# A change to a kernel

A Trainium2 kernel in raw Bass. Each change is traced through the code before it is run; then its result is given, and at the end why.

## The inputs

From the reference program:

~~~python
kernel_name = 'mk_prb_d1_jaxref_r8_bd2c1e'
~~~

The reference program's inputs, by name, type and shape:

~~~text
L0_attn_resid_stream: float32 [8, 256, 128]
L0_attn_attn_mask: int32 [2, 256]
L0_attn_W_q: float32 [16, 128, 64]
L0_attn_W_k: float32 [16, 128, 64]
L0_attn_W_v: float32 [16, 128, 64]
L0_attn_W_o: float32 [16, 64, 128]
L0_attn_b_q: float32 [16, 64]
L0_attn_b_k: float32 [16, 64]
L0_attn_b_v: float32 [16, 64]
L0_attn_b_o: float32 [128]
L0_attn_ln_w: float32 [128]
L0_attn_ln_b: float32 [128]
L0_ffn_W1: float32 [512, 128]
L0_ffn_b1: float32 [512]
L0_ffn_W2: float32 [128, 512]
L0_ffn_b2: float32 [128]
~~~

## The kernel

This version passes the check below. Parts that the changes do not touch are left out, as marked.

~~~python
import numpy as np
import concourse.bass as bass
from concourse import mybir
from contextlib import ExitStack
F32 = mybir.dt.float32
F32R = mybir.dt.float32r
ACT = mybir.ActivationFunctionType
ALU = mybir.AluOpType
AX = mybir.AxisListType
P = 128
B, S, D = 8, 256, 128
H, E = 16, 64
FF = 512
EPS = 1e-5
PAIRS = H // 2
TILES = S // P
NT = B * TILES
# ... lines 18 to 37 stand in the diff
    out = []
    for b in range(-1, B + 1):
        n = 0
        for i in range(PAIRS):
            for kind, index, off in UNITS[i]:
                if 0 <= b + off < B:
                    out.append((b, i, kind, index, b + off, n % 2))
                n += 1
    return out
ALL = all_units()
WHERE = {(u[2], u[3], u[4]): n for n, u in enumerate(ALL)}
# ... lines 49 to 53 left out
def same_bank_before(n):
    return next((m for m in range(n - 1, -1, -1) if ALL[m][5] == ALL[n][5]), None)
COPIES_PER_BATCH = {w: sum(COPIER[k] == w for u in UNITS for k, _, _ in u) for w in ("act", "dve")}
def attention_ffn_kernel(nc, resid, attn_mask, w_q, w_k, w_v, w_o, b_q, b_k, b_v, b_o, ln_w, ln_b,
                         w1, b1, w2, b2, out):
    ctx = ExitStack()
    with ctx:
        def sb(name, shape, dt=F32):
            return ctx.enter_context(nc.sbuf_tensor(name, shape, dt))
        def sem(name):
            return ctx.enter_context(nc.semaphore(name))
        ident = sb("ident", [P, P])
        ones = sb("ones", [P, P])
        tri = sb("tri", [P, 2, P])
        wq_raw = sb("wq_raw", [P, H * E])
        wk_raw = sb("wk_raw", [P, H * E])
        wv_raw = sb("wv_raw", [P, H * E])
        raw = {"q": wq_raw, "k": wk_raw, "v": wv_raw}
        whi = {n: sb(f"w{n}_hi", [P, H * E], F32R) for n in "qkv"}
        wlo = {n: sb(f"w{n}_lo", [P, H * E], F32R) for n in "qkv"}
        wo = sb("wo", [P, PAIRS, D])
        w1_raw = sb("w1_raw", [P, FC, D])
        w2_raw = sb("w2_raw", [D, FF])
        w_abs = sb("w_abs", [P, FF])
        w_below = sb("w_below", [P, FF])
        w1_tern = sb("w1_tern", [P, FC, D])
        w2_tern = sb("w2_tern", [D, FF])
        w1T = sb("w1T", [D, FC, P], F32R)
        w2T = sb("w2T", [P, FC, D])
        abs_sum = sb("abs_sum", [P, 2])
        thr = sb("thr", [P, 2])
        nthr = sb("nthr", [P, 2])
        NVEC = 2 * PAIRS + 2 + FC
        vec_rows = sb("vec_rows", [NVEC, P])
        vecs = sb("vecs", [P, NVEC])
        BQ, BK, LW, LB, B1 = 0, PAIRS, 2 * PAIRS, 2 * PAIRS + 1, 2 * PAIRS + 2
        bv_all = sb("bv_all", [P, H * E])
        bo_all = sb("bo_all", [P, D])
        b2_all = sb("b2_all", [P, D])
# ... lines 93 to 106 stand in the diff
        xnT_lo = sb("xnT_lo", [D, S], F32R)
        x2T = sb("x2T", [D, S])
        x2T_hi = sb("x2T_hi", [D, S], F32R)
        x2T_lo = sb("x2T_lo", [D, S], F32R)
        qT = sb("qT", [P, PAIRS, S])
        kT = sb("kT", [P, PAIRS, S])
        v = sb("v", [P, TILES, H * E])
        hT = sb("hT", [P, FC, S])
        zT = sb("zT", [P, PAIRS, S])
        out_sb = sb("out_sb", [P, TILES, D])
        W = S + P
        prob = sb("prob", [P, NP_BUF, 2, W])
        pT_wide = sb("pT_wide", [P, NPT_BUF, 2, S])
        pT_narrow = sb("pT_narrow", [P, NPT_BUF, 2, P])
        row_max = sb("row_max", [P, NP_BUF, 4])
        neg_max = sb("neg_max", [P, NP_BUF, 4])
        row_sum = sb("row_sum", [P, NP_BUF, 4])
        inv_sum = sb("inv_sum", [P, NP_BUF, 4])
        s_ps = ctx.enter_context(nc.psum_tensor("s_ps", [P, 2, 2, 512], F32))
        ptw_ps = ctx.enter_context(nc.psum_tensor("ptw_ps", [P, 2, S], F32))
        ptn_ps = ctx.enter_context(nc.psum_tensor("ptn_ps", [P, 512], F32))
        m_ps = [ctx.enter_context(nc.psum_tensor(f"m_ps{n}", [P, 512], F32)) for n in range(2)]
        x_in = [sem("x_in0"), sem("x_in1")]
        w_in = {n: sem(f"w{n}_in") for n in "qkv"}
        wo_in = sem("wo_in")
        w12_in = sem("w12_in")
        vec_in = sem("vec_in")
        bias_in = sem("bias_in")
        consts = sem("consts")
        pool_chain = sem("pool_chain")
        dve_chain = sem("dve_chain")
        act_chain = sem("act_chain")
# ... lines 139 to 145 stand in the diff
        abs_total = sem("abs_total")
        tern_ready = sem("tern_ready")
        w1T_ready = sem("w1T_ready")
        w2T_ready = sem("w2T_ready")
        ffn_w_ready = sem("ffn_w_ready")
        res_ready = sem("res_ready")
        norm_ready = sem("norm_ready")
        scores_ready = sem("scores_ready")
        max_ready = sem("max_ready")
        exp_done = sem("exp_done")
        inv_ready = sem("inv_ready")
        prob_ready = sem("prob_ready")
        ptw_ready = sem("ptw_ready")
        ptn_ready = sem("ptn_ready")
        ptw_copied = sem("ptw_copied")
        ptn_copied = sem("ptn_copied")
        units_ready = sem("units_ready")
        act_copied = sem("act_copied")
        dve_copied = sem("dve_copied")
# ... lines 165 to 170 stand in the diff
        out_done = sem("out_done")
        def at(b, rep, value, per_batch):
            return value if isinstance(b, int) else b * per_batch + (value - rep * per_batch)
        def wait(eng, s, b, rep, value, per_batch):
            if value > 0:
                eng.wait_ge(s, at(b, rep, value, per_batch))
        def wait_slot(eng, s, b, rep, slot):
            wait(eng, s, b, rep, PAIRS * rep + slot + 1, PAIRS)
        def wait_unit(eng, b, rep, n):
            wait(eng, units_ready, b, rep, units_done(n), PER_BATCH)
        def wait_copy(eng, b, rep, n):
            who, value = copies_done(n)
            wait(eng, copied[who], b, rep, value, COPIES_PER_BATCH[who])
        def slot_units(rep, i):
            return [(n, u) for n, u in enumerate(ALL) if u[0] == rep and u[1] == i]
        def batches(eng, body):
            for b in range(-1, REGULAR):
                body(b, b)
            with eng.Fori(REGULAR, B - 1) as b:
                body(b, REGULAR)
            body(B - 1, B - 1)
# ... lines 192 to 199 stand in the diff
            x_v = resid.rearrange("b (t p) d -> p (b t) d", p=P)
            sp.dma_start(x_all[:, 0:TILES, :], x_v[:, 0:TILES, :]).then_inc(x_in[0], 16)
# ... lines 202 to 210 stand in the diff
                    return
                wait_copy(sp, b, rep, WHERE["o", 1, rep - 1])
                sp.dma_start(out_v[b - 1], out_sb[:, :, :]).then_inc(out_done, 16)
            batches(sp, body)
            sp.wait_ge(out_done, 16 * B)
        @block.gpsimd
        def _(pool):
# ... lines 218 to 251 stand in the diff
            act.dma_start(vec_rows[BQ:BQ + PAIRS, :], b_q.rearrange("(p two) e -> p (two e)", two=2)).then_inc(vec_in, 16)
            act.dma_start(vec_rows[BK:BK + PAIRS, :], b_k.rearrange("(p two) e -> p (two e)", two=2)).then_inc(vec_in, 16)
# ... lines 254 to 278 stand in the diff
                if kind in "qk":
                    wait_unit(act, b, rep, n)
                    dst, col = (qT, BQ + index) if kind == "q" else (kT, BK + index)
                    nc.scalar.activation(dst[:, index, :], m[:, 0:S], ACT.Identity,
                                         bias=vecs[:, col:col + 1]).then_inc(act_copied, 1)
                elif kind == "f":
                    wait_unit(act, b, rep, n)
                    nc.scalar.activation(hT[:, index, :], m[:, 0:S], ACT.Relu,
                                         bias=vecs[:, B1 + index:B1 + index + 1]).then_inc(act_copied, 1)
                elif kind == "x" and index == "n":
                    wait_unit(act, b, rep, n)
                    nc.scalar.activation(xnT_hi[:, :], m[:, 0:S], ACT.Copy).then_inc(xnhi_ready, 1)
                elif kind == "x":
# ... lines 292 to 328 stand in the diff
                    act.wait_ge(w2T_ready, 1)
# ... lines 330 to 337 stand in the diff
            count = [0]
            def link(ins):
# ... lines 340 to 376 stand in the diff
                                        ALU.subtract).then_inc(w_lo_done, 1)
            def ternary(w, dst, n):
# ... lines 379 to 394 stand in the diff
                    wait(dve, xnhi_ready, b, rep, ub + 1, 1)
                    nc.vector.tensor_tensor(xnT_lo[:, :], m[:, 0:S], xnT_hi[:, :].bitcast(F32), ALU.subtract)\
                        .then_inc(dve_copied, 1)
                elif kind == "x":
                    wait(dve, x2_ready, b, rep, ub + 1, 1)
                    nc.vector.tensor_copy(x2T_hi[:, :], x2T[:, :]).then_inc(x2hi_ready, 1)
                    wait(dve, x2hi_ready, b, rep, ub + 1, 1)
                    nc.vector.tensor_tensor(x2T_lo[:, :], x2T[:, :], x2T_hi[:, :].bitcast(F32), ALU.subtract)\
                        .then_inc(dve_copied, 1)
                elif kind == "z":
                    wait_unit(dve, b, rep, n)
                    nc.vector.tensor_copy(zT[:, index, :], m[:, 0:S]).then_inc(dve_copied, 1)
                elif kind == "o":
                    wait_unit(dve, b, rep, n)
                    if index == 0:
                        wait(dve, out_done, b, rep, 16 * (rep - 1), 16)
                    row = (b - 1) * TILES + index
# ... lines 412 to 456 stand in the diff
            pe.wait_ge(consts, 3)
            pe.wait_ge(vec_in, 16 * 5)
            nc.tensor.transpose(ptn_ps[:, 0:NVEC], vec_rows[:, :], ident[0:NVEC, 0:NVEC]).then_inc(vecs_T, 1)
            def split_product(dst, lhs_hi, lhs_lo, rhs_hi, rhs_lo):
                nc.tensor.matmul(dst, lhs_lo, rhs_hi, start=True, stop=False)
                nc.tensor.matmul(dst, lhs_hi, rhs_lo, start=False, stop=False)
                return nc.tensor.matmul(dst, lhs_hi, rhs_hi, start=False, stop=True)
            def unit(n, u, b, rep):
                _, i, kind, index, ub, bank = u
                m = m_ps[bank]
                before = same_bank_before(n)
                if before is not None:
                    wait_copy(pe, b, rep, before)
# ... lines 470 to 483 stand in the diff
                    nc.tensor.matmul(m[:, 0:S], w1T[:, index, :], xnT_lo[:, :], start=True, stop=False)
                    last = nc.tensor.matmul(m[:, 0:S], w1T[:, index, :], xnT_hi[:, :], start=False, stop=True)
                elif kind == "x":
                    if index == "n":
                        wait(pe, norm_ready, b, rep, ub + 1, 1)
                    src = xn_cur if index == "n" else xh_cur
                    for t in range(TILES):
                        last = nc.tensor.transpose(m[:, t * P:t * P + P], src[:, t, :], ident[:, :])
                elif kind == "o":
                    if rep == 1 and index == 0:
                        pe.wait_ge(wo_in, 16)
                    if index == 0:
                        wait_copy(pe, b, rep, WHERE["f", FC - 1, ub])
                        wait_copy(pe, b, rep, WHERE["z", PAIRS - 1, ub])
                    toks = slice(index * P, index * P + P)
                    for c in range(FC):
                        nc.tensor.matmul(m[:, 0:D], hT[:, c, toks], w2T[:, c, :], start=(c == 0), stop=False)
                    for p in range(PAIRS):
                        last = nc.tensor.matmul(m[:, 0:D], zT[:, p, toks], wo[:, p, :], start=False, stop=(p == PAIRS - 1))
# ... lines 503 to 510 stand in the diff
                        nc.tensor.matmul(m[h * E:h * E + E, 0:S], v[:, 0, cols], pT_wide[:, j, h, :],
                                         start=True, stop=False)
                    for h in range(2):
                        cols = slice((2 * index + h) * E, (2 * index + h) * E + E)
                        last = nc.tensor.matmul(m[h * E:h * E + E, P:S], v[:, 1, cols], pT_narrow[:, j, h, :],
                                                start=False, stop=True)
                last.then_inc(units_ready, 1)
            def scores(b, rep, i):
                wait_copy(pe, b, rep, WHERE["k", i, rep])
                wait_slot(pe, exp_done, b, rep, i - 2)
                for part in range(2):
                    for h in range(2):
                        rows = slice(h * E, h * E + E)
                        bank = s_ps[:, i % 2, h, :]
                        if part == 0:
                            nc.tensor.matmul(bank[:, 0:S], qT[rows, i, P:S], kT[rows, i, :], start=True, stop=True)
                        else:
# ... lines 528 to 559 stand in the diff
                    last.then_inc(w1T_ready, 1)
                    for c in range(FC):
# ... lines 562 to 567 stand in the diff
        "L0_ffn_W1", "L0_ffn_b1", "L0_ffn_W2", "L0_ffn_b2"]
def kernel(**inputs):
    import concourse.bacc as bacc
    from concourse.bass_utils import run_bass_kernel_spmd
    nc = bacc.Bacc("TRN2", target_bir_lowering=False, num_devices=1)
# ... lines 573 to 577 left out
    args.append(nc.dram_tensor("out", (B, S, D), F32, kind="ExternalOutput").ap())
# ... lines 579 to 581 left out
~~~

## The check

Each version is built for the chip and then run in the instruction-level simulator with its race detector on. The run must end, and the outputs must be finite and agree with the reference within bounds. A version can fail by a data race, a semaphore race, a deadlock, NaN or inf, wrong values, a read of memory that it has not written, or a refusal by the build. The simulator fills memory that was never written with NaN and refuses most reads of bytes that still belong to an earlier tile.

## Change 1, to the kernel above

~~~diff
--- before.py
+++ after.py
@@ -18,20 +18,27 @@
 FC = FF // P
 SCALE = E ** -0.5
 MASKED = -3.0e38
-LAG = 2
+LAG_T = 2
+LAG_Z = 3
 NP_BUF = 4
 NPT_BUF = 2
+LN_SLOTS = (0, 1, 2, 3, 5)
 REGULAR = 2
-UNITS = [
-    [("q", 2, 0), ("k", 2, 0), ("v", (0, 1), 0), ("z", 6, -1)],
-    [("q", 3, 0), ("k", 3, 0), ("z", 7, -1)],
-    [("q", 4, 0), ("k", 4, 0), ("o", 0, -1), ("o", 1, -1), ("z", 0, 0)],
-    [("q", 5, 0), ("k", 5, 0), ("v", (1, 0), 0), ("f", 0, 0), ("z", 1, 0)],
-    [("q", 6, 0), ("k", 6, 0), ("v", (1, 1), 0), ("f", 1, 0), ("z", 2, 0)],
-    [("q", 7, 0), ("k", 7, 0), ("f", 2, 0), ("f", 3, 0), ("x", "n", 1), ("x", "h", 1), ("z", 3, 0)],
-    [("q", 0, 1), ("k", 0, 1), ("z", 4, 0)],
-    [("q", 1, 1), ("k", 1, 1), ("v", (0, 0), 1), ("z", 5, 0)],
-]
+def slot_plan(i):
+    pair = (i + 1) % PAIRS
+    late = (i - LAG_Z) % PAIRS
+    ahead = int(i + 1 >= PAIRS)
+    first = {3: [("o", 1, -1)]}.get(i, [])
+    extra = {0: [("v", (0, 0), 0)],
+             1: [("v", (0, 1), 0)],
+             2: [("o", 0, -1)],
+             4: [("v", (1, 0), 0), ("f", 0, 0)],
+             5: [("v", (1, 1), 0), ("f", 1, 0), ("f", 2, 0)],
+             6: [("f", 3, 0), ("x", "n", 1), ("x", "h", 1)]}.get(i, [])
+    return ["scores", ("q", pair, ahead), "turn_wide", ("k", pair, ahead), "turn_narrow",
+            *first, ("z", late, 0 if i >= LAG_Z else -1), *extra]
+PLAN = [slot_plan(i) for i in range(PAIRS)]
+UNITS = [[u for u in steps if not isinstance(u, str)] for steps in PLAN]
 COPIER = {"q": "act", "k": "act", "v": "dve", "f": "act", "x": "dve", "o": "dve", "z": "dve"}
 PER_BATCH = sum(len(u) for u in UNITS)
 def all_units():
@@ -93,14 +100,11 @@
         bias_out = sb("bias_out", [P, D])
         x_all = sb("x_all", [P, NT, D])
         x_res = sb("x_res", [P, NT, D])
-        xn_all = sb("xn_all", [P, NT, D])
-        stats = sb("stats", [P, NT, 6])
-        mv1 = sb("mv1", [P, NT, 2])
-        mv2 = sb("mv2", [P, NT, 2])
-        veps = sb("veps", [P, NT])
-        std = sb("std", [P, NT])
-        r1 = sb("r1", [P, NT])
-        r2 = sb("r2", [P, NT])
+        stats = sb("stats", [P, TILES, 6])
+        mv = [sb(f"mv{n}", [P, TILES, 2]) for n in range(2)]
+        veps = [sb(f"veps{n}", [P, TILES]) for n in range(2)]
+        rstd = [sb(f"rstd{n}", [P, TILES]) for n in range(2)]
+        power = sb("power", [P, TILES])
         xn_cur = sb("xn_cur", [P, TILES, D])
         xh_cur = sb("xh_cur", [P, TILES, D])
         xnT_hi = sb("xnT_hi", [D, S], F32R)
@@ -139,7 +143,10 @@
         w_hi_done = sem("w_hi_done")
         w_lo_done = sem("w_lo_done")
         var_ready = sem("var_ready")
-        std_ready = sem("std_ready")
+        rstd_ready = sem("rstd_ready")
+        stats_done = sem("stats_done")
+        mv_done = sem("mv_done")
+        xn_done = sem("xn_done")
         vecs_T = sem("vecs_T")
         vecs_ready = sem("vecs_ready")
         abs_ready = sem("abs_ready")
@@ -165,6 +172,7 @@
         copied = {"act": act_copied, "dve": dve_copied}
         xnhi_ready = sem("xnhi_ready")
         x2_ready = sem("x2_ready")
+        wv_lo_done = sem("wv_lo_done")
         x2hi_ready = sem("x2hi_ready")
         masked = sem("masked")
         maxed = sem("maxed")
@@ -192,8 +200,8 @@
             body(B, B)
         def has_scores(rep):
             return 0 <= rep < B
-        def has_tail(rep, i):
-            return 0 <= PAIRS * rep + i - LAG < PAIRS * B
+        def has_pair(rep, i):
+            return 0 <= PAIRS * rep + i < PAIRS * B
         block = ctx.enter_context(nc.Block())
         @block.sync
         def _(sp):
@@ -202,9 +210,15 @@
             for n, w in (("q", w_q), ("k", w_k)):
                 sp.dma_start(raw[n][:, :].rearrange("d (h e) -> d h e", h=H),
                              w.rearrange("h d e -> d h e")).then_inc(w_in[n], 16)
+            sp.dma_start(w1_raw[:, :, :], w1.rearrange("(c p) d -> p c d", p=P)).then_inc(w12_in, 16)
+            sp.dma_start(w2_raw[:, :], w2).then_inc(w12_in, 16)
+            sp.dma_start(wv_raw[:, :].rearrange("d (h e) -> d h e", h=H),
+                         w_v.rearrange("h d e -> d h e")).then_inc(w_in["v"], 16)
             sp.dma_start(x_all[:, TILES:NT, :], x_v[:, TILES:NT, :]).then_inc(x_in[1], 16)
+            sp.dma_start(bv_all[:, :], b_v.rearrange("(a h) e -> a (h e)", a=1).broadcast_to([P, H * E])).then_inc(bias_in, 16)
             sp.dma_start(bo_all[:, :], b_o.rearrange("(a d) -> a d", a=1).broadcast_to([P, D])).then_inc(bias_in, 16)
             sp.dma_start(b2_all[:, :], b2.rearrange("(a d) -> a d", a=1).broadcast_to([P, D])).then_inc(bias_in, 16)
+            sp.dma_start(wo[:, :, :], w_o.rearrange("(p two) e d -> (two e) p d", two=2)).then_inc(wo_in, 16)
             out_v = out.rearrange("b (t p) d -> b p t d", p=P)
             def body(b, rep):
                 if not 1 <= rep:
@@ -218,34 +232,46 @@
             nc.gpsimd.memset(ident[:, :], 0.0).then_inc(pool_chain, 1)
             nc.gpsimd.memset(tri[:, :, :], 0.0).then_inc(pool_chain, 1)
             nc.gpsimd.memset(ones[:, :], 1.0).then_inc(consts, 1)
+            nc.gpsimd.memset(power[:, :], -0.5)
             pool.wait_ge(pool_chain, 2)
             nc.gpsimd.affine_select(out=ident[:, :], in_=ident[:, :], compare_op=ALU.not_equal, fill=1.0,
                                     base=0, pattern=[[-1, P]], channel_multiplier=1).then_inc(consts, 1)
             nc.gpsimd.affine_select(out=tri[:, :, :], in_=tri[:, :, :], compare_op=ALU.is_ge, fill=MASKED,
                                     base=0, pattern=[[0, 2], [-1, P]], channel_multiplier=1).then_inc(consts, 1)
-            pool.wait_ge(bias_in, 32)
-            nc.gpsimd.tensor_tensor(bias_out[:, :], bo_all[:, :], b2_all[:, :], ALU.add).then_inc(pool_chain, 1)
-            pool.wait_ge(pool_chain, 3)
-            for s in x_in:
-                pool.wait_ge(s, 16)
-            for t in range(0, NT, TILES):
-                last = nc.gpsimd.tensor_tensor(x_res[:, t:t + TILES, :], x_all[:, t:t + TILES, :],
-                                               bias_out[:, :].unsqueeze(1).broadcast_to([P, TILES, D]), ALU.add)
-            last.then_inc(res_ready, 1)
+            def inverse_root(n, b, rep, lb):
+                wait(pool, var_ready, b, rep, 2 * lb + n + 1, 2)
+                nc.gpsimd.tensor_tensor(rstd[n][:, :], veps[n][:, :], power[:, :], ALU.pow).then_inc(rstd_ready, 1)
             def body(b, rep):
+                if rep == -1:
+                    inverse_root(0, b, rep, 0)
+                    inverse_root(1, b, rep, 0)
+                    pool.wait_ge(w_hi_done, 3)
+                    nc.gpsimd.tensor_tensor(wlo["v"][:, :], raw["v"][:, :], whi["v"][:, :].bitcast(F32),
+                                            ALU.subtract).then_inc(wv_lo_done, 1)
                 for i in range(PAIRS):
-                    if not 0 <= PAIRS * rep + i - 1 < PAIRS * B:
-                        continue
-                    wait_slot(pool, inv_ready, b, rep, i - 1)
-                    j = (i - 1) % NP_BUF
-                    nc.gpsimd.tensor_tensor(prob[:, j, 0, S:W], prob[:, j, 0, S:W],
-                                            inv_sum[:, j, 2:3].broadcast_to([P, P]), ALU.mult)
-                    nc.gpsimd.tensor_scalar(prob[:, j, 1, S:W], prob[:, j, 1, S:W], inv_sum[:, j, 3:4], 0.0,
-                                            ALU.mult, ALU.add)
-                    for h in range(2):
-                        last = nc.gpsimd.tensor_scalar(prob[:, j, h, 0:S], prob[:, j, h, 0:S],
-                                                       inv_sum[:, j, h:h + 1], 0.0, ALU.mult, ALU.add)
-                    last.then_inc(prob_ready, 1)
+                    if has_pair(rep, i - 1):
+                        wait_slot(pool, inv_ready, b, rep, i - 1)
+                        j = (i - 1) % NP_BUF
+                        nc.gpsimd.tensor_tensor(prob[:, j, 0, S:W], prob[:, j, 0, S:W],
+                                                inv_sum[:, j, 2:3].broadcast_to([P, P]), ALU.mult)
+                        nc.gpsimd.tensor_scalar(prob[:, j, 1, S:W], prob[:, j, 1, S:W], inv_sum[:, j, 3:4], 0.0,
+                                                ALU.mult, ALU.add)
+                        for h in range(2):
+                            last = nc.gpsimd.tensor_scalar(prob[:, j, h, 0:S], prob[:, j, h, 0:S],
+                                                           inv_sum[:, j, h:h + 1], 0.0, ALU.mult, ALU.add)
+                        last.then_inc(prob_ready, 1)
+                    if 0 <= rep < B - 1 and i in (LN_SLOTS[1], LN_SLOTS[3]):
+                        inverse_root(LN_SLOTS.index(i) // 2, b, rep, rep + 1)
+                    if rep == 0 and i == 1:
+                        pool.wait_ge(bias_in, 48)
+                        nc.gpsimd.tensor_tensor(bias_out[:, :], bo_all[:, :], b2_all[:, :], ALU.add)\
+                            .then_inc(pool_chain, 1)
+                        pool.wait_ge(pool_chain, 3)
+                        for t in range(0, NT, TILES):
+                            last = nc.gpsimd.tensor_tensor(x_res[:, t:t + TILES, :], x_all[:, t:t + TILES, :],
+                                                           bias_out[:, :].unsqueeze(1).broadcast_to([P, TILES, D]),
+                                                           ALU.add)
+                        last.then_inc(res_ready, 1)
             batches(pool, body)
         @block.scalar
         def _(act):
@@ -254,25 +280,13 @@
             act.dma_start(vec_rows[LW:LW + 1, :], ln_w.rearrange("(a d) -> a d", a=1)).then_inc(vec_in, 16)
             act.dma_start(vec_rows[LB:LB + 1, :], ln_b.rearrange("(a d) -> a d", a=1)).then_inc(vec_in, 16)
             act.dma_start(vec_rows[B1:B1 + FC, :], b1.rearrange("(c p) -> c p", p=P)).then_inc(vec_in, 16)
-            act.dma_start(wv_raw[:, :].rearrange("d (h e) -> d h e", h=H),
-                          w_v.rearrange("h d e -> d h e")).then_inc(w_in["v"], 16)
-            act.dma_start(bv_all[:, :], b_v.rearrange("(a h) e -> a (h e)", a=1).broadcast_to([P, H * E])).then_inc(w_in["v"], 16)
-            act.dma_start(w1_raw[:, :, :], w1.rearrange("(c p) d -> p c d", p=P)).then_inc(w12_in, 16)
-            act.dma_start(w2_raw[:, :], w2).then_inc(w12_in, 16)
-            act.dma_start(wo[:, :, :], w_o.rearrange("(p two) e d -> (two e) p d", two=2)).then_inc(wo_in, 16)
-            def square_root(n, lo, hi):
-                act.wait_ge(var_ready, n)
-                nc.scalar.activation(std[:, lo:hi], veps[:, lo:hi], ACT.Sqrt).then_inc(std_ready, 1)
             def high_part(name):
-                act.wait_ge(w_in[name], 32 if name == "v" else 16)
+                act.wait_ge(w_in[name], 16)
                 nc.scalar.activation(whi[name][:, :], raw[name][:, :], ACT.Copy).then_inc(w_hi_done, 1)
-            square_root(1, 0, TILES)
             high_part("q")
-            square_root(2, 0, TILES)
             act.wait_ge(vecs_T, 1)
             nc.scalar.activation(vecs[:, :], ptn_ps[:, 0:NVEC], ACT.Copy).then_inc(vecs_ready, 1)
             act.wait_ge(vecs_ready, 1)
-            high_part("k")
             def copy_unit(n, u, b, rep):
                 _, _, kind, index, _, bank = u
                 m = m_ps[bank]
@@ -292,37 +306,33 @@
                     wait_unit(act, b, rep, n)
                     nc.scalar.activation(x2T[:, :], m[:, 0:S], ACT.Identity, bias=vecs[:, LB:LB + 1],
                                          scale=vecs[:, LW:LW + 1]).then_inc(x2_ready, 1)
-            def body(b, rep):
-                for i in range(PAIRS):
-                    if has_tail(rep, i):
-                        j = (i - LAG) % NPT_BUF
-                        prev = PAIRS * rep + i - LAG - NPT_BUF
-                        if prev >= 0:
-                            wait_unit(act, b, rep, WHERE["z", prev % PAIRS, prev // PAIRS])
-                        wait_slot(act, ptw_ready, b, rep, i - LAG)
-                        nc.scalar.activation(pT_wide[:, j, :, :], ptw_ps[:, :, :], ACT.Copy).then_inc(ptw_copied, 1)
-                    if rep == -1 and i == 6:
-                        high_part("v")
-                        act.wait_ge(w12_in, 32)
-                        nc.scalar.activation(w_abs[:, :], w1_raw[:, :, :].rearrange("p c d -> p (c d)"), ACT.Abs,
-                                             accum_out=abs_sum[:, 0:1]).then_inc(act_chain, 1)
-                        act.wait_ge(act_chain, 1)
-                        nc.scalar.activation(w_abs[:, :], w2_raw[:, :], ACT.Abs, accum_out=abs_sum[:, 1:2])\
-                            .then_inc(abs_ready, 1)
-                    for n, u in slot_units(rep, i):
-                        copy_unit(n, u, b, rep)
-                    if has_scores(rep):
-                        wait_slot(act, max_ready, b, rep, i)
-                        j = i % NP_BUF
-                        for h in range(2):
-                            nc.scalar.activation(prob[:, j, h, 0:S], s_ps[:, i % 2, h, 0:S], ACT.Exp,
-                                                 bias=neg_max[:, j, h:h + 1], scale=SCALE,
-                                                 accum_out=row_sum[:, j, h:h + 1])
-                            last = nc.scalar.activation(prob[:, j, h, S:W], s_ps[:, i % 2, h, S:W], ACT.Exp,
-                                                        bias=neg_max[:, j, 2 + h:3 + h], scale=SCALE,
-                                                        accum_out=row_sum[:, j, 2 + h:3 + h])
-                        last.then_inc(exp_done, 1)
-                if rep == -1:
+            def exponentials(b, rep, i, h):
+                j = i % NP_BUF
+                if h == 0:
+                    wait_slot(act, max_ready, b, rep, i)
+                nc.scalar.activation(prob[:, j, h, 0:S], s_ps[:, i % 2, h, 0:S], ACT.Exp, bias=neg_max[:, j, h:h + 1],
+                                     scale=SCALE, accum_out=row_sum[:, j, h:h + 1])
+                last = nc.scalar.activation(prob[:, j, h, S:W], s_ps[:, i % 2, h, S:W], ACT.Exp,
+                                            bias=neg_max[:, j, 2 + h:3 + h], scale=SCALE,
+                                            accum_out=row_sum[:, j, 2 + h:3 + h])
+                if h == 1:
+                    last.then_inc(exp_done, 1)
+            def copy_wide(b, rep, i):
+                prev = i - LAG_T - NPT_BUF
+                if has_pair(rep, prev):
+                    wait_unit(act, b, rep, WHERE["z", prev % PAIRS, rep + prev // PAIRS])
+                wait_slot(act, ptw_ready, b, rep, i - LAG_T)
+                nc.scalar.activation(pT_wide[:, (i - LAG_T) % NPT_BUF, :, :], ptw_ps[:, :, :], ACT.Copy)\
+                    .then_inc(ptw_copied, 1)
+            def prepare_ffn(step):
+                if step == 0:
+                    act.wait_ge(w12_in, 32)
+                    nc.scalar.activation(w_abs[:, :], w1_raw[:, :, :].rearrange("p c d -> p (c d)"), ACT.Abs,
+                                         accum_out=abs_sum[:, 0:1]).then_inc(act_chain, 1)
+                    act.wait_ge(act_chain, 1)
+                    nc.scalar.activation(w_abs[:, :], w2_raw[:, :], ACT.Abs, accum_out=abs_sum[:, 1:2])\
+                        .then_inc(abs_ready, 1)
+                else:
                     act.wait_ge(w1T_ready, 1)
                     nc.scalar.activation(w1T[:, :, :].rearrange("d c p -> d (c p)"), ptn_ps[:, :], ACT.Copy)\
                         .then_inc(ffn_w_ready, 1)
@@ -330,8 +340,25 @@
                     nc.scalar.activation(w2T[:, :, :].rearrange("p c d -> p (c d)"),
                                          ptw_ps[:, :, :].rearrange("p a b -> p (a b)"), ACT.Copy)\
                         .then_inc(ffn_w_ready, 1)
-                    square_root(3, TILES, NT)
-                    square_root(4, TILES, NT)
+            def body(b, rep):
+                for i in range(PAIRS):
+                    units = slot_units(rep, i)
+                    if rep == -1 and i == PAIRS - 1:
+                        high_part("k")
+                    if has_pair(rep, i - 1):
+                        exponentials(b, rep, i - 1, 0)
+                    for n, u in units[:1]:
+                        copy_unit(n, u, b, rep)
+                    if has_pair(rep, i - 1):
+                        exponentials(b, rep, i - 1, 1)
+                    if has_pair(rep, i - LAG_T):
+                        copy_wide(b, rep, i)
+                    for n, u in units[1:]:
+                        copy_unit(n, u, b, rep)
+                    if rep == 0 and i < 2:
+                        prepare_ffn(i)
+                if rep == -1:
+                    high_part("v")
             batches(act, body)
         @block.vector
         def _(dve):
@@ -340,37 +367,44 @@
                 count[0] += 1
                 ins.then_inc(dve_chain, 1)
                 dve.wait_ge(dve_chain, count[0])
-            def variances(src, mv, lo, hi):
-                for t in range(lo, hi):
-                    last = nc.vector.bn_stats(stats[:, t, :], src[:, t, :])
-                link(last)
-                for t in range(lo, hi):
-                    last = nc.vector.bn_aggr(mv[:, t, :], stats[:, t, :])
-                link(last)
-                nc.vector.tensor_scalar(veps[:, lo:hi], mv[:, lo:hi, 1], EPS, None, ALU.add).then_inc(var_ready, 1)
-            def layernorms(group, lo, hi):
-                dve.wait_ge(x_in[group], 16)
-                variances(x_all, mv1, lo, hi)
-                dve.wait_ge(std_ready, 2 * group + 1)
-                link(nc.vector.reciprocal(r1[:, lo:hi], std[:, lo:hi]))
-                for t in range(lo, hi):
-                    last = nc.vector.tensor_scalar(xn_all[:, t, :], x_all[:, t, :], mv1[:, t, 0:1], r1[:, t:t + 1],
+            def tiles_of(b, t):
+                n = b * TILES + t
+                return slice(n, n + 1) if isinstance(b, int) else bass.ds(n, 1)
+            def ln_statistics(n, b, rep, lb):
+                for t in range(TILES):
+                    src = x_all[:, tiles_of(b + (lb - rep), t), :] if n == 0 else xn_cur[:, t:t + 1, :]
+                    last = nc.vector.bn_stats(stats[:, t, :], src.rearrange("p a d -> p (a d)"))
+                last.then_inc(stats_done, 1)
+            def ln_variance(n, b, rep, lb):
+                if rep == -1:
+                    dve.wait_ge(stats_done, n + 1)
+                for t in range(TILES):
+                    last = nc.vector.bn_aggr(mv[n][:, t, :], stats[:, t, :])
+                last.then_inc(mv_done, 1)
+                wait(dve, mv_done, b, rep, 2 * lb + n + 1, 2)
+                nc.vector.tensor_scalar(veps[n][:, :], mv[n][:, :, 1], EPS, None, ALU.add).then_inc(var_ready, 1)
+            def ln_apply(n, b, rep, lb):
+                wait(dve, rstd_ready, b, rep, 2 * lb + n + 1, 2)
+                dst = (xn_cur, xh_cur)[n]
+                for t in range(TILES):
+                    src = x_all[:, tiles_of(b + (lb - rep), t), :] if n == 0 else xn_cur[:, t:t + 1, :]
+                    last = nc.vector.tensor_scalar(dst[:, t:t + 1, :], src, mv[n][:, t, 0:1], rstd[n][:, t:t + 1],
                                                    ALU.subtract, ALU.mult)
-                link(last)
-                variances(xn_all, mv2, lo, hi)
-                dve.wait_ge(std_ready, 2 * group + 2)
-                link(nc.vector.reciprocal(r2[:, lo:hi], std[:, lo:hi]))
-            def normalise(b):
-                for t in range(TILES):
-                    n = b * TILES + t
-                    if isinstance(b, int):
-                        tile, one = slice(n, n + 1), slice(n, n + 1)
-                    else:
-                        tile, one = bass.ds(n, 1), bass.ds(n, 1)
-                    nc.vector.tensor_copy(xn_cur[:, t:t + 1, :], xn_all[:, tile, :])
-                    last = nc.vector.tensor_scalar(xh_cur[:, t:t + 1, :], xn_all[:, tile, :], mv2[:, one, 0],
-                                                   r2[:, one], ALU.subtract, ALU.mult)
-                last.then_inc(norm_ready, 1)
+                last.then_inc(xn_done if n == 0 else norm_ready, 1)
+                if n == 0:
+                    wait(dve, xn_done, b, rep, lb + 1, 1)
+            def ln_stage(stage, b, rep, lb):
+                if stage == 0:
+                    ln_statistics(0, b, rep, lb)
+                elif stage == 1:
+                    ln_variance(0, b, rep, lb)
+                elif stage == 2:
+                    ln_apply(0, b, rep, lb)
+                    ln_statistics(1, b, rep, lb)
+                elif stage == 3:
+                    ln_variance(1, b, rep, lb)
+                else:
+                    ln_apply(1, b, rep, lb)
             def low_part(name, n):
                 dve.wait_ge(w_hi_done, n)
                 nc.vector.tensor_tensor(wlo[name][:, :], raw[name][:, :], whi[name][:, :].bitcast(F32),
@@ -379,16 +413,15 @@
                 link(nc.vector.tensor_scalar(w_below[:, :], w, nthr[:, n:n + 1], None, ALU.is_lt))
                 return nc.vector.scalar_tensor_tensor(out=dst, in0=w, scalar=thr[:, n:n + 1], in1=w_below[:, :],
                                                       op0=ALU.is_gt, op1=ALU.subtract)
-            layernorms(0, 0, TILES)
-            normalise(0)
+            dve.wait_ge(x_in[0], 16)
+            for stage in range(len(LN_SLOTS)):
+                ln_stage(stage, -1, -1, 0)
             def copy_unit(n, u, b, rep):
                 _, _, kind, index, ub, bank = u
                 m = m_ps[bank]
                 if kind == "v":
                     half, t = index
                     wait_unit(dve, b, rep, n)
-                    if rep == -1:
-                        dve.wait_ge(w_in["v"], 32)
                     cols = slice(half * 512, half * 512 + 512)
                     nc.vector.tensor_tensor(v[:, t, cols], m[:, :], bv_all[:, cols], ALU.add).then_inc(dve_copied, 1)
                 elif kind == "x" and index == "n":
@@ -412,45 +445,56 @@
                     tile = slice(row, row + 1) if isinstance(b, int) else bass.ds(row, 1)
                     nc.vector.tensor_tensor(out_sb[:, index:index + 1, :], m[:, 0:D].unsqueeze(1), x_res[:, tile, :],
                                             ALU.add).then_inc(dve_copied, 1)
+            def inverse_sums(b, rep, i):
+                wait_slot(dve, exp_done, b, rep, i)
+                j = i % NP_BUF
+                nc.vector.reciprocal(inv_sum[:, j, :], row_sum[:, j, :]).then_inc(inv_ready, 1)
+            def row_maxima(b, rep, i):
+                wait_slot(dve, scores_ready, b, rep, i)
+                sc = s_ps[:, i % 2, :, :]
+                j = i % NP_BUF
+                diag = sc[:, :, P:W]
+                mask = tri[:, :, :].rearrange("p a k -> p (a k)").unsqueeze(1).broadcast_to([P, 2, 2 * P])
+                nc.vector.tensor_tensor(diag, diag, mask, ALU.add).then_inc(masked, 1)
+                wait_slot(dve, masked, b, rep, i)
+                nc.vector.reduce_max(row_max[:, j, 0:2], sc[:, :, 0:S], AX.X)
+                nc.vector.reduce_max(row_max[:, j, 2:4], sc[:, :, S:W], AX.X).then_inc(maxed, 1)
+                wait_slot(dve, maxed, b, rep, i)
+                nc.vector.tensor_scalar(neg_max[:, j, :], row_max[:, j, :], -SCALE, None, ALU.mult)\
+                    .then_inc(max_ready, 1)
+            def copy_narrow(b, rep, i):
+                wait_slot(dve, ptn_ready, b, rep, i - LAG_T)
+                nc.vector.tensor_copy(pT_narrow[:, (i - LAG_T) % NPT_BUF, :, :],
+                                      ptn_ps[:, 0:S].rearrange("p (h q) -> p h q", h=2)).then_inc(ptn_copied, 1)
+            def ternary_weights():
+                dve.wait_ge(abs_total, 1)
+                link(nc.vector.tensor_scalar(thr[:, :], ptn_ps[:, 64:66], 0.5 / (FF * D), 0.5 * EPS, ALU.mult, ALU.add))
+                link(nc.vector.tensor_scalar(nthr[:, :], thr[:, :], -1.0, None, ALU.mult))
+                link(ternary(w1_raw[:, :, :].rearrange("p c d -> p (c d)"),
+                             w1_tern[:, :, :].rearrange("p c d -> p (c d)"), 0))
+                ternary(w2_raw[:, :], w2_tern[:, :], 1).then_inc(tern_ready, 1)
             def body(b, rep):
                 for i in range(PAIRS):
-                    if 0 <= PAIRS * rep + i - 1 < PAIRS * B:
-                        wait_slot(dve, exp_done, b, rep, i - 1)
-                        j = (i - 1) % NP_BUF
-                        nc.vector.reciprocal(inv_sum[:, j, :], row_sum[:, j, :]).then_inc(inv_ready, 1)
+                    if rep == -1 and i == PAIRS - 1:
+                        low_part("q", 1)
+                        low_part("k", 2)
+                    if has_pair(rep, i - 1):
+                        inverse_sums(b, rep, i - 1)
                     if has_scores(rep):
-                        wait_slot(dve, scores_ready, b, rep, i)
-                        sc = s_ps[:, i % 2, :, :]
-                        j = i % NP_BUF
-                        diag = sc[:, :, P:W]
-                        mask = tri[:, :, :].rearrange("p a k -> p (a k)").unsqueeze(1).broadcast_to([P, 2, 2 * P])
-                        nc.vector.tensor_tensor(diag, diag, mask, ALU.add).then_inc(masked, 1)
-                        wait_slot(dve, masked, b, rep, i)
-                        nc.vector.reduce_max(row_max[:, j, 0:2], sc[:, :, 0:S], AX.X)
-                        nc.vector.reduce_max(row_max[:, j, 2:4], sc[:, :, S:W], AX.X).then_inc(maxed, 1)
-                        wait_slot(dve, maxed, b, rep, i)
-                        nc.vector.tensor_scalar(neg_max[:, j, :], row_max[:, j, :], -SCALE, None, ALU.mult)\
-                            .then_inc(max_ready, 1)
-                    if has_tail(rep, i):
-                        wait_slot(dve, ptn_ready, b, rep, i - LAG)
-                        nc.vector.tensor_copy(pT_narrow[:, (i - LAG) % NPT_BUF, :, :],
-                                              ptn_ps[:, 0:S].rearrange("p (h q) -> p h q", h=2)).then_inc(ptn_copied, 1)
-                    if rep == -1 and i == 6:
-                        for n, name in enumerate("qkv"):
-                            low_part(name, n + 1)
+                        row_maxima(b, rep, i)
+                    if has_pair(rep, i - LAG_T):
+                        copy_narrow(b, rep, i)
+                    if rep == 0 and i == 0:
+                        dve.wait_ge(x_in[1], 16)
+                        dve.wait_ge(bias_in, 48)
+                    if rep == 1 and i == 0:
+                        dve.wait_ge(res_ready, 1)
                     for n, u in slot_units(rep, i):
                         copy_unit(n, u, b, rep)
-                    if i == 3 and 0 <= rep < B - 1:
-                        normalise(b + 1)
-                if rep == -1:
-                    dve.wait_ge(abs_total, 1)
-                    link(nc.vector.tensor_scalar(thr[:, :], ptn_ps[:, 64:66], 0.5 / (FF * D), 0.5 * EPS, ALU.mult, ALU.add))
-                    link(nc.vector.tensor_scalar(nthr[:, :], thr[:, :], -1.0, None, ALU.mult))
-                    link(ternary(w1_raw[:, :, :].rearrange("p c d -> p (c d)"),
-                                 w1_tern[:, :, :].rearrange("p c d -> p (c d)"), 0))
-                    ternary(w2_raw[:, :], w2_tern[:, :], 1).then_inc(tern_ready, 1)
-                    layernorms(1, TILES, NT)
-                    dve.wait_ge(res_ready, 1)
+                    if 0 <= rep < B - 1 and i in LN_SLOTS:
+                        ln_stage(LN_SLOTS.index(i), b, rep, rep + 1)
+                    if rep == 0 and i == 1:
+                        ternary_weights()
             batches(dve, body)
         @block.tensor
         def _(pe):
@@ -470,14 +514,14 @@
                 if kind in "qk":
                     if rep == -1:
                         pe.wait_ge(w_lo_done, 1 if kind == "q" else 2)
-                    if index in (0, 1):
+                    if index == 0:
                         wait_copy(pe, b, rep, WHERE["x", "h", ub])
                     cols = slice(index * P, index * P + P)
                     last = split_product(m[:, 0:S], whi[kind][:, cols], wlo[kind][:, cols], x2T_hi[:, :], x2T_lo[:, :])
                 elif kind == "v":
                     half, t = index
-                    if rep == -1:
-                        pe.wait_ge(w_lo_done, 3)
+                    if rep == 0:
+                        pe.wait_ge(wv_lo_done, 1)
                     cols, toks = slice(half * 512, half * 512 + 512), slice(t * P, t * P + P)
                     last = split_product(m[:, :], x2T_hi[:, toks], x2T_lo[:, toks], whi["v"][:, cols], wlo["v"][:, cols])
                 elif kind == "f":
@@ -503,8 +547,8 @@
                 else:
                     if index in (0, PAIRS // 2):
                         wait_copy(pe, b, rep, WHERE["v", (index // (PAIRS // 2), 1), ub])
-                    wait_slot(pe, ptw_copied, b, rep, i - LAG)
-                    wait_slot(pe, ptn_copied, b, rep, i - LAG)
+                    wait_slot(pe, ptw_copied, b, rep, i - LAG_Z)
+                    wait_slot(pe, ptn_copied, b, rep, i - LAG_Z)
                     j = index % NPT_BUF
                     for h in range(2):
                         cols = slice((2 * index + h) * E, (2 * index + h) * E + E)
@@ -528,32 +572,29 @@
                             last = nc.tensor.matmul(bank[:, S:W], qT[rows, i, 0:P], kT[rows, i, 0:P],
                                                     start=True, stop=True)
                 last.then_inc(scores_ready, 1)
-            def transposes(b, rep, i):
-                if rep == 0 and i == LAG:
+            def turn_wide(b, rep, i):
+                if rep == 0 and i == LAG_T:
                     pe.wait_ge(ffn_w_ready, 2)
-                wait_slot(pe, prob_ready, b, rep, i - LAG)
-                wait_slot(pe, ptw_copied, b, rep, i - LAG - 1)
-                wait_slot(pe, ptn_copied, b, rep, i - LAG - 1)
-                j = (i - LAG) % NP_BUF
+                wait_slot(pe, prob_ready, b, rep, i - LAG_T)
+                wait_slot(pe, ptw_copied, b, rep, i - LAG_T - 1)
+                j = (i - LAG_T) % NP_BUF
                 for h in range(2):
                     nc.tensor.transpose(ptw_ps[:, h, 0:P], prob[:, j, h, S:W], ident[:, :])
                     last = nc.tensor.transpose(ptw_ps[:, h, P:S], prob[:, j, h, 0:P], ident[:, :])
                 last.then_inc(ptw_ready, 1)
+            def turn_narrow(b, rep, i):
+                wait_slot(pe, ptn_copied, b, rep, i - LAG_T - 1)
+                j = (i - LAG_T) % NP_BUF
                 for h in range(2):
                     last = nc.tensor.transpose(ptn_ps[:, h * P:h * P + P], prob[:, j, h, P:S], ident[:, :])
                 last.then_inc(ptn_ready, 1)
-            def body(b, rep):
-                for i in range(PAIRS):
-                    if has_scores(rep):
-                        scores(b, rep, i)
-                    if has_tail(rep, i):
-                        transposes(b, rep, i)
-                    for n, u in slot_units(rep, i):
-                        unit(n, u, b, rep)
-                if rep == -1:
+            def prepare_ffn(step):
+                if step == 0:
                     pe.wait_ge(abs_ready, 1)
                     pe.wait_ge(vecs_ready, 1)
-                    nc.tensor.matmul(ptn_ps[:, 64:66], ones[:, :], abs_sum[:, :], start=True, stop=True).then_inc(abs_total, 1)
+                    nc.tensor.matmul(ptn_ps[:, 64:66], ones[:, :], abs_sum[:, :], start=True, stop=True)\
+                        .then_inc(abs_total, 1)
+                else:
                     pe.wait_ge(tern_ready, 1)
                     for c in range(FC):
                         last = nc.tensor.transpose(ptn_ps[:, c * P:c * P + P], w1_tern[:, c, :], ident[:, :])
@@ -562,6 +603,23 @@
                         last = nc.tensor.transpose(ptw_ps[:, c // 2, (c % 2) * P:(c % 2) * P + P],
                                                    w2_tern[:, c * P:c * P + P], ident[:, :])
                     last.then_inc(w2T_ready, 1)
+            def body(b, rep):
+                for i in range(PAIRS):
+                    units = iter(slot_units(rep, i))
+                    for step in PLAN[i]:
+                        if step == "scores":
+                            if has_scores(rep):
+                                scores(b, rep, i)
+                        elif step == "turn_wide":
+                            if has_pair(rep, i - LAG_T):
+                                turn_wide(b, rep, i)
+                        elif step == "turn_narrow":
+                            if has_pair(rep, i - LAG_T):
+                                turn_narrow(b, rep, i)
+                        elif 0 <= rep + step[2] < B:
+                            unit(*next(units), b, rep)
+                    if rep == 0 and i < 2:
+                        prepare_ffn(i)
             batches(pe, body)
 _INS = ["L0_attn_resid_stream", "L0_attn_attn_mask", "L0_attn_W_q", "L0_attn_W_k", "L0_attn_W_v", "L0_attn_W_o",
         "L0_attn_b_q", "L0_attn_b_k", "L0_attn_b_v", "L0_attn_b_o", "L0_attn_ln_w", "L0_attn_ln_b",
~~~

### Trace

1. Hunks in order.
- Constants and plan: LAG becomes LAG_T=2 and LAG_Z=3; `slot_plan` builds PLAN and UNITS, which set m_ps banks.
- Buffers: xn_all, mv1/mv2, std and r1/r2 go; mv, veps, rstd (two each) and `power` arrive; stats shrinks.
- Semaphores: rstd_ready, stats_done, mv_done, xn_done and wv_lo_done are new; std_ready goes.
- `has_pair` replaces `has_tail`.
- SP: takes over the w1, w2, wv, bv and wo loads; bias_in now totals 48.
- Pool: `power` memset, `inverse_root`, wlo["v"], and a later x_res.
- ACT: exponentials move one slot later and split by head; `copy_wide`; FFN preparation moves to rep 0.
- DVE: layernorm in five stages per batch; ternary weights in rep 0.
- PE: waits for v, z and q/k; split transposes; plan-driven body.

2. Unit plan. Each slot has q, k, z (24), plus 4 v, 4 f, 2 o and 2 x: PER_BATCH = 36; `all_units` restarts n at 0 in every batch, so bank parity repeats. DVE copies 16 and ACT 20. For rep -1 the units are x n and x h (slot 6), then q0 and k0 (slot 7). The PE test `0 <= rep + step[2] < B` matches the filter in `all_units`, so `next(units)` stays aligned. For rep 8, z5, z6, z7 run in slots 0 to 2, o0 in slot 2 and o1 in slot 3.

3. Can single buffers be overwritten early? v half 0 is written in slots 0 and 1; its last reader z3 ran in slot 6 of the previous batch. Half 1 is written in slots 4 and 5, after z7 in slot 2. hT is written by f from slot 4, after o1 in slot 3. zT[0] is written after z0, and `*first` puts o1 before z0. x2T and xnT are rewritten after the x units of slot 6, which follow q7, k7 and f3 on PE. MATMULs complete in program order by the Trainium skill's TensorE page, so each copier's `wait_unit` covers those earlier reads; for the x units it is ACT's `wait_unit`, and DVE waits on ACT's xnhi_ready and x2_ready.

4. Probability pipeline, pair p. Scores run in slot p, exp in p+1, Pool scaling in p+1, transposes in p+2 and z in p+3. pT_wide[p%2] is rewritten in slot p+4; `copy_wide` has prev = i-4 = p and waits for its z. pT_narrow's next write follows DVE's own copy of that z in slot p+3. prob[p%4] is rewritten in p+5, after ACT has waited for units of later slots. At rep 8, slot 0, exponentials gets i=-1: buffer 3, s_ps half 1, max_ready 64, all right for pair 63.

5. Do the head split and the transpose split deadlock? ACT in slot i issues exp h0 of i-1, then copies q. PE's q needs scores(i), which needs exp_done(i-2), issued in ACT's slot i-1. The k unit between turn_wide and turn_narrow needs the bank of slot i-1's last unit, copied in that slot. z needs q's copy. Every edge points back.

6. FFN preparation. Slot 0: ACT sums, PE writes ptn columns 64:66 after abs_ready and vecs_ready. Slot 1: DVE waits abs_total, PE waits tern_ready and transposes, ACT copies. The first turn_wide at slot 2 waits `ffn_w_ready, 2`. f first runs in slot 4. No collision on ptn or ptw remains.

7. Moved loads. `bias_in` gets three increments, and Pool and DVE wait 48. w12_in is 32 and w_in["v"] 16. whi/wlo of v reach PE through w_hi_done 3 and then `pe.wait_ge(wv_lo_done, 1)`. Pool lost its x_in waits before x_res; in slot 1 of rep 0 it first runs `inverse_root(0, ..., 1)`, waiting var_ready 3, which DVE raises after waiting for both x_in semaphores. That chain orders the loads.

8. DVE layernorm hazards. var_ready values are 1 and 2 for batch 0, 3 and 4 for batch 1; inside Fori they become 2(b+1)+n+1. `stats_done` is waited only when `rep == -1`. In rep 0, statistics end slot 0 and bn_aggr comes after the units of slot 1; between them DVE waits `masked` and `maxed`, raised by later DVE instructions, so the statistics are complete. mv_done covers the reads of mv and xn_done the second statistics' reads of xn_cur; norm_ready precedes x in slot 6.

9. `power` on Pool. Writer: `nc.gpsimd.memset(power[:, :], -0.5)`, with no then_inc. Reader: `tensor_tensor(rstd[n][:, :], veps[n][:, :], power[:, :], ALU.pow)`. Which wait orders them? `pool.wait_ge(pool_chain, 2)` counts the ident and tri memsets, both earlier than this one. The two affine_selects raise consts, but Pool never waits on consts. The reader's only wait is var_ready 1; DVE reaches that from x_in[0], stats_done and mv_done, none of which descends from Pool. So the first pow is a read after write on one engine with no semaphore edge.

10. Does program order suffice? The Trainium skill's GPSIMD page says consecutive Pool instructions are no barrier between Q7 cores, yet each core serves the same 16 partitions of both, so on silicon the value should be present. The detector is another matter. This kernel waits on its own Pool semaphore for ident and tri before affine_select and for bias_out before x_res, both same-partition cases. Those waits suggest program order on Pool is not accepted as ordering. No printed Pool read after write goes without one.

11. Weighing. Banks, slots, counts and preloads close. The open access is `power`, written without an increment and read by the first `inverse_root`; values would be finite and right, so a failure would be an unordered access reported by the detector. That is likely but not certain, since same-core FIFO order may be credited. The forecast is a data race on `power`.

Verdict before the run: it fails with a data race (chance of passing: 46 in 100).

### Result

The version failed with a data race.

~~~text
RaceCondition: Single-core race (core 0)
READ(power) without proper synchronization with prior op WRITE(power) which is Pool instruction #8, but this READ is only synchronized with Pool instructions through #6.
Prior Instruction I-94 :  PL Memset out=[dt.float32@power_set:[[2, 128], [1, 2]]] mode=Const constant=3204448256 
Current Instruction I-103 :  PL TensorTensor wait:S[var_ready]>=1 out=[dt.float32@rstd0_set:[[2, 128], [1, 2]]] in=[dt.float32@veps0_set:[[2, 128], [1, 2]], dt.float32@power_set:[[2, 128], [1, 2]]] op=AluOpType.pow  update:S[rstd_ready]++1
~~~

## Trying a fix

Step 9 found it: READ(power) is I-103, the first `inverse_root` with `var_ready` at 1; the unordered WRITE is I-94, Pool #8, beyond the credited #6. The `power` memset must raise `pool_chain`, with the waits becoming 3 and, for `bias_out`, 4.

~~~diff
--- before.py
+++ after.py
@@ -233,6 +233,6 @@
             nc.gpsimd.memset(tri[:, :, :], 0.0).then_inc(pool_chain, 1)
             nc.gpsimd.memset(ones[:, :], 1.0).then_inc(consts, 1)
-            nc.gpsimd.memset(power[:, :], -0.5)
-            pool.wait_ge(pool_chain, 2)
+            nc.gpsimd.memset(power[:, :], -0.5).then_inc(pool_chain, 1)
+            pool.wait_ge(pool_chain, 3)
             nc.gpsimd.affine_select(out=ident[:, :], in_=ident[:, :], compare_op=ALU.not_equal, fill=1.0,
                                     base=0, pattern=[[-1, P]], channel_multiplier=1).then_inc(consts, 1)
@@ -267,5 +267,5 @@
                         nc.gpsimd.tensor_tensor(bias_out[:, :], bo_all[:, :], b2_all[:, :], ALU.add)\
                             .then_inc(pool_chain, 1)
-                        pool.wait_ge(pool_chain, 3)
+                        pool.wait_ge(pool_chain, 4)
                         for t in range(0, NT, TILES):
                             last = nc.gpsimd.tensor_tensor(x_res[:, t:t + TILES, :], x_all[:, t:t + TILES, :],
~~~

The ident, tri and `power` memsets now supply the three counts awaited before any `pow`, and the `bias_out` add supplies the fourth, so that later wait still covers it. Every printed use of `pool_chain` is on Pool, and no increment comes later. The remaining risk is a second fault that the early stop hid in the new layernorm stages or the moved loads; the recounted waits there close, so a pass is likely. Chance of passing: 80 in 100.

The patched version passed the check.

The pass confirms that the `power` race is gone and that nothing further showed behind it; the patched version was not run on a chip. The patch cures the fault with a real wait and keeps the whole change. It orders a little more than the read needs: the affine_selects now wait for the `power` memset as well. "must raise `pool_chain`" is too strong, since another semaphore with a counted wait would also order the read.

## Why change 1 failed

The message shows the check's rule: on Pool, program order alone does not order this read after its write, so a wait that covers the write or an explicit drain must stand between. Before the change `power` did not exist; ACT took the root.

On a chip (not run), likely only the checker objects: both operands start at the same partition, so each Q7 core reads what it wrote itself, and the affine_selects and the wait on DVE stand between.

The trace in hindsight. One detail of step 5 is wrong for slot 3: there o1 stands between k and z, so z0 waits for the copy of k, not of q; that edge still points back. Step 9 decided the case. The recounts of steps 2, 7 and 8 hold: 36 units, 16 DVE and 20 ACT copies, `bias_in` 48, `var_ready` 3 for the next batch.

Step 10 inferred from the kernel's other Pool waits that program order would not count. That was a guess about the checker, and the result settles it for this pair. The patched version also keeps the plan, slots and preloads that steps 2 to 8 traced, and the check accepts them there.

To carry over. When a change adds a constant written once by a GpSimd memset, check that on each engine that reads it, Pool included, a wait before the first read (on Pool itself a wait or an explicit drain) covers that memset, most simply by a semaphore which the memset raises. If it joins a shared chain semaphore, recount every threshold on that chain.
